# A change to a kernel

A Trainium2 kernel in Tile for eight cores. Each change is traced through the code before it is run; then its result is given, and at the end why.

## The reference

~~~python
import numpy as np
import jax
import jax.numpy as jnp
def _softmax(x, axis=-1):
    return jax.nn.softmax(x, axis=axis)
def _gelu(x):
    return jax.nn.gelu(x, approximate=True)
def _silu(x):
    return jax.nn.silu(x)
def _sigmoid(x):
    return jax.nn.sigmoid(x)
def _layernorm(x, axis=-1, eps=1e-05):
    m = jnp.mean(x, axis=axis, keepdims=True)
    v = jnp.var(x, axis=axis, keepdims=True)
    return (x - m) / jnp.sqrt(v + eps)
def _scatter_add(tgt, idx, src, axis=0):
    return tgt.at[idx].add(src)
def _segment_sum(src, seg, n):
    return jax.ops.segment_sum(src, seg, n)
kernel_name = 'mk_adj_resnorm_d1_adj_r2_5a28fe'
def setup_float32(seed: int=0):
    np.random.seed(seed)
    _w = jnp.asarray
    def _rec_inputs():
        import jax
        import jax.numpy as jnp
        _gk = jax.random.key(0)
        x = 7.22e-05 + 1 * jax.random.normal(jax.random.fold_in(_gk, 1), (128, 128, 512), jnp.float32)
        _a = jax.random.bernoulli(jax.random.fold_in(_gk, 2), 0.125, (128, 128, 128))
        _a = jnp.logical_or(_a, jnp.swapaxes(_a, -1, -2))
        _a = jnp.logical_or(_a, jnp.eye(128, dtype=bool))
        _af = _a.astype(jnp.float32)
        _af = _af * jax.random.uniform(jax.random.fold_in(_gk, 3), (128, 128, 128), jnp.float32, 0.05, 4.42607)
        adj = _af
        return (x, adj)
    x, adj = _rec_inputs()
    def _L0_gnn_setup():
        import jax, jax.numpy as jnp
        import numpy as np
        NUM_HEADS = 16
        key = jax.random.key(0)
        ks = jax.random.split(key, 7)
        B, N, D = (16, 256, 512)
        return {'x': jax.random.normal(ks[0], (B, N, D), dtype=jnp.float32), 'spatial_encoding': jax.random.normal(ks[1], (B, N, N), dtype=jnp.float32), 'edge_encoding': jax.random.normal(ks[2], (B, N, N), dtype=jnp.float32), 'Wq': jax.random.normal(ks[3], (D, D), dtype=jnp.float32) * D ** (-0.5), 'Wk': jax.random.normal(ks[4], (D, D), dtype=jnp.float32) * D ** (-0.5), 'Wv': jax.random.normal(ks[5], (D, D), dtype=jnp.float32) * D ** (-0.5), 'Wo': jax.random.normal(ks[6], (D, D), dtype=jnp.float32) * D ** (-0.5)}
    _L0_gnn_all = _L0_gnn_setup()
    _L0_gnn_in = {k: v for k, v in _L0_gnn_all.items() if k in ('Wq', 'Wk', 'Wv', 'Wo')}
    del _L0_gnn_all
    return {'x': x, 'adj': adj, 'L0_gnn_Wq': _L0_gnn_in['Wq'], 'L0_gnn_Wk': _L0_gnn_in['Wk'], 'L0_gnn_Wv': _L0_gnn_in['Wv'], 'L0_gnn_Wo': _L0_gnn_in['Wo']}
def reference_float32(x, adj, L0_gnn_Wq, L0_gnn_Wk, L0_gnn_Wv, L0_gnn_Wo):
    import jax
    import jax.numpy as jnp
    def _L0_gnn_ref(x, spatial_encoding, edge_encoding, Wq, Wk, Wv, Wo):
        import jax, jax.numpy as jnp
        import numpy as np
        NUM_HEADS = 16
        B, N, D = x.shape
        H = NUM_HEADS
        hd = D // H
        scale = D ** (-0.5)
        def split_heads(t):
            return t.reshape(B, N, H, hd).transpose(0, 2, 1, 3)
        q = split_heads(x @ Wq.T)
        k = split_heads(x @ Wk.T)
        v = split_heads(x @ Wv.T)
        bias = (spatial_encoding + edge_encoding)[:, None]
        a = jnp.einsum('bhnd,bhmd->bhnm', q, k) * scale + bias
        row_nonzero = jnp.any(a != 0, axis=-1, keepdims=True)
        a = jnp.where(row_nonzero, a, -jnp.inf)
        p = jax.nn.softmax(a, axis=-1)
        p = jnp.where(jnp.isnan(p), 0.0, p)
        o = jnp.einsum('bhnm,bhmd->bhnd', p, v)
        o = o.transpose(0, 2, 1, 3).reshape(B, N, D)
        return o @ Wo.T
    x = _layernorm(x + _L0_gnn_ref(x, adj, adj, L0_gnn_Wq, L0_gnn_Wk, L0_gnn_Wv, L0_gnn_Wo), axis=-1)
    return x
_drawn_inputs = setup_float32
def setup_float32(seed=0):
    import zlib
    import numpy as np
    out = dict(_drawn_inputs(seed))
    spreads = {}
    factors = {}
    for name, (base, spread) in spreads.items():
        noise = np.random.default_rng([zlib.crc32(name.encode()), seed]).standard_normal(out[name].shape)
        drawn = base * np.exp(spread * noise) if base else spread * noise
        out[name] = jnp.asarray(drawn.astype(out[name].dtype))
    for name, factor in factors.items():
        out[name] = (out[name] * factor).astype(out[name].dtype)
    return out
def setup_inputs():
    return {k: jnp.asarray(v).astype(jnp.bfloat16) for k, v in setup_float32(0).items()}
def reference(**inputs):
    out = reference_float32(**{k: v.astype(jnp.float32) for k, v in inputs.items()})
    return jax.tree.map(lambda v: v.astype(jnp.bfloat16), out)
~~~

## The kernel

This version passes the check below.

~~~python
from concourse import mybir, bass
from concourse.masks import make_identity
from concourse.libnrt import PhysicalAddress, get_dma_mask_from_physical, logical_to_physical_core_id
ACT = mybir.ActivationFunctionType
ALU = mybir.AluOpType
BF = mybir.dt.bfloat16
F32 = mybir.dt.float32
POOL, SP = mybir.EngineType.Pool, mybir.EngineType.SP
NB, N, D, H, HD = 16, 128, 512, 16, 32
XG = (1, 1, 2, 4, 8)
BIG = 1e30
def input_shard_spec():
    return {
        "x": (("core_a", "core_b", "hbm"), None, None),
        "adj": (("core_a", "core_b", "hbm"), None, None),
    }
def kernel(tc, ins, outs):
    nc = tc.nc
    out = outs[0]
    recv = nc.dram_tensor("recv_y", [8, NB, N, D], BF)
    with (
        tc.sbuf_pool(name="const", bufs=1) as const,
        tc.sbuf_pool(name="work", bufs=2) as work,
        tc.sbuf_pool(name="small", bufs=3) as small,
        tc.psum_pool(name="ps", bufs=1) as ps,
    ):
        wt = {k: const.tile([128, 4, D], BF, name=f"wt_{k}") for k in ("q", "k", "v", "o")}
        xT = [const.tile([128, 4, n * N], BF, name=f"xT{i}") for i, n in enumerate(XG)]
        x_sb = const.tile([128, NB, D], BF, name="x_sb")
        adj = const.tile([128, NB, N], BF, name="adj")
        xt_of = []
        for i, n in enumerate(XG):
            xt_of += [(xT[i], k) for k in range(n)]
        def load_xt(i):
            b0 = sum(XG[:i])
            nc.sync.dma_start_transpose(xT[i][:], ins["x"][b0:b0 + XG[i]].rearrange("b n d -> (b n) d"))
        def load_wt(k):
            nc.sync.dma_start_transpose(wt[k][:], ins[f"L0_gnn_W{k}"][:, :])
        def load_adj(lo, hi):
            nc.sync.dma_start(out=adj[:, lo:hi, :], in_=ins["adj"][lo:hi].rearrange("b n m -> n b m"))
        def load_x(lo, hi):
            nc.sync.dma_start(out=x_sb[:, lo:hi, :], in_=ins["x"][lo:hi].rearrange("b n d -> n b d"))
        load_xt(0)
        load_wt("q")
        load_wt("k")
        load_adj(0, 4)
        load_wt("v")
        load_xt(1)
        load_xt(2)
        load_wt("o")
        load_xt(3)
        load_x(0, 2)
        load_xt(4)
        load_adj(4, NB)
        load_x(2, NB)
        idf = const.tile([128, 128], F32, name="idf")
        make_identity(nc, idf[:])
        idb = const.tile([128, 128], BF, name="idb")
        nc.vector.tensor_copy(idb[:], idf[:])
        turn = [0]
        def psw(shape, dt, name):
            turn[0] += 1
            return ps.tile(shape, dt, name=name, tag=f"w{turn[0] % 3}")
        v_tiles = [const.tile([128, H, HD + 1], BF, name=f"v{k}") for k in range(2)]
        for v in v_tiles:
            nc.gpsimd.memset(v[:, :, HD:HD + 1], 1.0)
        proj = {}
        def project_qk(b, name):
            xt, i = xt_of[b]
            p = psw([128, 4, N], F32, "pp")
            for c in range(4):
                for dk in range(4):
                    nc.tensor.matmul(p[:, c, :], lhsT=wt[name][:, dk, c * 128:(c + 1) * 128], rhs=xt[:, dk, i * N:(i + 1) * N], start=dk == 0, stop=dk == 3)
            t = proj[name, b] = work.tile([128, 4, N], BF, name=f"{name}T")
            if name == "q":
                nc.scalar.mul(t[:], p[:], 0.5 * D ** -0.5)
            else:
                nc.scalar.copy(t[:], p[:])
        def project_v(b):
            xt, i = xt_of[b]
            p = psw([128, D], F32, "pp")
            for dk in range(4):
                nc.tensor.matmul(p[:], lhsT=xt[:, dk, i * N:(i + 1) * N], rhs=wt["v"][:, dk, :], start=dk == 0, stop=dk == 3)
            nc.scalar.copy(v_tiles[b % 2][:, :, 0:HD], p[:].rearrange("p (h d) -> p h d", h=H))
        mhalf = const.tile([128, 1], F32, name="mhalf")
        nc.gpsimd.memset(mhalf[:], -0.5)
        ys = {}
        def head(s):
            return 4 * (s % 4) + s // 4
        class Batch:
            def __init__(self, b):
                self.b = b
            def scores(self):
                qT, kT = proj["q", self.b], proj["k", self.b]
                self.S = [ps.tile([128, 4, N], F32, name=f"S{j}", tag=f"S{j}") for j in range(4)]
                for c in range(4):
                    for j in range(4):
                        r = slice(32 * j, 32 * j + 32)
                        nc.tensor.matmul(self.S[j][:, c, :], lhsT=qT[r, c, :], rhs=kT[r, c, :], start=True, stop=True, tile_position=(32 * j, 0))
                self.nm = small.tile([128, H], F32, name="nm")
                self.P = work.tile([128, H, N], BF, name="P")
                self.na = [None, None]
            def bias_max(self, lo, hi):
                for s in range(lo, hi):
                    if s % 8 == 0:
                        self.na[s // 8] = work.tile([128, 8, N], F32, name=f"na{s // 8}")
                    nc.vector.tensor_tensor_reduce(out=self.na[s // 8][:, s % 8, :], in0=self.S[s // 4][:, s % 4, :], in1=adj[:, self.b, :], scale=-2.0, scalar=3e38, op0=ALU.add, op1=ALU.min, accum_out=self.nm[:, s:s + 1])
            def shift(self, half, eng=None):
                na = self.na[half]
                (eng or nc.gpsimd).tensor_tensor(na[:], na[:], self.nm[:, 8 * half:8 * half + 8].unsqueeze(2).to_broadcast([128, 8, N]), op=ALU.subtract)
            def expo(self, half):
                nc.scalar.activation(self.P[:, 8 * half:8 * half + 8, :], self.na[half][:], ACT.Exp, scale=-1.0)
            def zero_rows(self):
                self.zb = small.tile([128, H], F32, name="zb")
                nc.gpsimd.tensor_scalar(self.zb[:], self.nm[:], 0.0, BIG, op0=ALU.is_equal, op1=ALU.mult)
            def p_transpose(self, half):
                if half == 0:
                    self.PT = work.tile([128, H, N], BF, name="PT")
                    self.o_sb = work.tile([128, H, HD], BF, name="o_sb")
                    self.po = [None, None]
                p = self.pt = psw([128, 8, N], BF, "ptp")
                for s in range(8):
                    nc.tensor.transpose(p[:, s, :], self.P[:, 8 * half + s, :], idb[:])
            def p_evict(self, half, copy):
                copy(self.PT[:, 8 * half:8 * half + 8, :], self.pt[:])
            def pv(self, half):
                v = v_tiles[self.b % 2]
                po = self.po[half] = psw([128, 8, HD + 1], F32, "po")
                for s in range(8):
                    nc.tensor.matmul(po[:, s, :], lhsT=self.PT[:, 8 * half + s, :], rhs=v[:, head(8 * half + s), :], start=True, stop=True)
            def norm_steps(self, half):
                t = small.tile([128, 8], F32, name="t")
                den = small.tile([128, 8], F32, name="den")
                def test():
                    nc.vector.scalar_tensor_tensor(t[:], self.po[half][:, :, HD], -127.998, self.zb[:, 8 * half:8 * half + 8], op0=ALU.add, op1=ALU.mult)
                def guard():
                    nc.vector.tensor_tensor(den[:], t[:], self.po[half][:, :, HD], op=ALU.max)
                def recip():
                    nc.vector.reciprocal(den[:], den[:])
                def scale():
                    ov = self.o_sb[:].rearrange("p (c j) d -> p j c d", j=4)
                    nc.vector.tensor_tensor(
                        ov[:, 2 * half:2 * half + 2], self.po[half][:, :, 0:HD].rearrange("p (j c) d -> p j c d", j=2),
                        den[:].rearrange("p (j c) -> p j c", j=2).unsqueeze(3).to_broadcast([128, 2, 4, HD]), op=ALU.mult)
                return [test, guard, recip, scale]
            def o_transpose(self):
                pt = self.ot = psw([128, 4, N], BF, "otp")
                of = self.o_sb[:].rearrange("p h d -> p (h d)")
                for c in range(4):
                    nc.tensor.transpose(pt[:, c, :], of[:, c * 128:(c + 1) * 128], idb[:])
            def o_evict(self):
                self.oT = work.tile([128, 4, N], BF, name="oT")
                nc.scalar.copy(self.oT[:], self.ot[:])
            def project_o(self, on_pe):
                self.on_pe = on_pe
                py = self.py = ps.tile([128, D], F32, name="py", tag="py", bufs=1)
                if on_pe:
                    nc.tensor.matmul(py[:], lhsT=idb[:], rhs=x_sb[:, self.b, :], start=True, stop=False)
                for c in range(4):
                    nc.tensor.matmul(py[:], lhsT=self.oT[:, c, :], rhs=wt["o"][:, c, :], start=c == 0 and not on_pe, stop=c == 3)
                self.z = py
            def z_evict(self):
                if not self.on_pe:
                    z = self.z = work.tile([128, D], F32, name="z", bufs=3)
                    nc.scalar.copy(z[:], self.py[:])
            def z_add(self):
                if not self.on_pe:
                    nc.gpsimd.tensor_tensor(self.z[:], self.z[:], x_sb[:, self.b, :], op=ALU.add)
            def stats(self):
                self.st = small.tile([128, 6], F32, name="st")
                nc.vector.bn_stats(self.st[:], self.z[:])
            def aggr(self):
                self.mv = small.tile([128, 2], F32, name="mv")
                nc.vector.bn_aggr(self.mv[:], self.st[:])
            def var_eps(self):
                self.ve = small.tile([128, 1], F32, name="ve")
                nc.vector.tensor_scalar_add(self.ve[:], self.mv[:, 1:2], 1e-5)
            def rstd(self):
                rs = self.rs = small.tile([128, 2], F32, name="rs")
                nc.gpsimd.tensor_tensor(rs[:, 0:1], self.ve[:], mhalf[:], op=ALU.pow)
                nc.gpsimd.tensor_scalar(rs[:, 1:2], self.mv[:, 0:1], -1.0, rs[:, 0:1], op0=ALU.mult, op1=ALU.mult)
            def apply(self):
                y = self.y = const.tile([128, D], BF, name=f"y{self.b}")
                nc.scalar.activation(y[:], self.z[:], ACT.Identity, bias=self.rs[:, 1:2], scale=self.rs[:, 0:1])
                ys[self.b] = y
        def send(cc, bs):
            for arm in tc.SwitchCoreId([POOL, SP], n=256):
                rank = arm.logical % 8
                root = logical_to_physical_core_id(arm.logical - rank, arm.node_id_4)
                if rank == 0:
                    if bs[0] == 0:
                        cc.wait_entry_barrier(synchronizes=[recv[:]])
                    total = sum(bin(get_dma_mask_from_physical(logical_to_physical_core_id(arm.logical + r, arm.node_id_4), root)).count("1") for r in range(1, 8))
                    for b in bs:
                        nc.sync.dma_start(out=out[b], in_=ys[b][:])
                        cc.wait_inc(cc.sems[b], total, acquire=[recv[:, b]])
                        nc.sync.dma_start(
                            out=out[:].rearrange("(r b) n d -> b r (n d)", b=NB)[b, 1:8].rearrange("r (q e) -> q r e", q=16),
                            in_=recv[:, b].rearrange("r n d -> r (n d)")[1:8].rearrange("r (q e) -> q r e", q=16),
                        )
                else:
                    pa = PhysicalAddress.from_phys(root, node_id=arm.node_id_4)
                    mask = get_dma_mask_from_physical(int(arm) % 128, root)
                    for b in bs:
                        cc.remote_dma(recv[rank, b], ys[b][:], remote_sem=cc.sems[b], pid=pa.pnc, routing_id=pa.rid, dma_engine_mask=mask)
        def period(p, cc):
            cur = Batch(p)
            B[p] = cur
            p1 = B.get(p - 1)
            p2 = B.get(p - 2)
            p3 = B.get(p - 3)
            p4 = B.get(p - 4)
            nxt = p + 1 < NB
            cur.scores()
            if p2:
                p2.o_transpose()
            cur.bias_max(0, 4)
            if p1:
                p1.p_transpose(0)
                p1.expo(1)
                p1.p_evict(0, nc.vector.tensor_copy)
            if p2:
                p2.o_evict()
            cur.bias_max(4, 8)
            cur.shift(0)
            if nxt:
                project_qk(p + 1, "q")
            if p1:
                p1.p_transpose(1)
                p1.p_evict(1, nc.scalar.copy)
            if nxt:
                project_qk(p + 1, "k")
            if p4:
                p4.apply()
            if p1:
                p1.pv(0)
                p1.pv(1)
            cur.bias_max(8, NB)
            cur.shift(1)
            cur.zero_rows()
            cur.expo(0)
            if p4:
                send(cc, [p - 4])
            if p2:
                p2.project_o(False)
                p2.z_evict()
                p2.z_add()
            if p3:
                p3.stats()
            n0, n1 = (p1.norm_steps(0), p1.norm_steps(1)) if p1 else ([], [])
            for k in range(4):
                if p1:
                    n0[k]()
                    n1[k]()
                if k == 0 and p3:
                    p3.aggr()
                if k == 1 and p3:
                    p3.var_eps()
            if p3:
                p3.rstd()
            project_v(p)
        def tail(cc):
            p15, p14, p13, p12 = (B[NB - k] for k in range(1, 5))
            p14.o_transpose()
            p14.o_evict()
            p15.p_transpose(0)
            p12.apply()
            p15.expo(1)
            p15.p_evict(0, nc.vector.tensor_copy)
            p14.project_o(True)
            p15.p_transpose(1)
            p15.p_evict(1, nc.scalar.copy)
            p13.stats()
            send(cc, [NB - 4])
            p13.aggr()
            p14.stats()
            p13.var_eps()
            p13.rstd()
            p14.aggr()
            p15.pv(0)
            p15.pv(1)
            p13.apply()
            p14.var_eps()
            p14.rstd()
            send(cc, [NB - 3])
            p14.apply()
            n0, n1 = p15.norm_steps(0), p15.norm_steps(1)
            for k in range(4):
                n0[k]()
                n1[k]()
            send(cc, [NB - 2])
            p15.o_transpose()
            p15.o_evict()
            p15.project_o(True)
            p15.stats()
            p15.aggr()
            p15.var_eps()
            p15.rstd()
            p15.apply()
            send(cc, [NB - 1])
        B = {}
        engines = {mybir.EngineType.PE, mybir.EngineType.DVE, mybir.EngineType.Activation, POOL}
        with tc.manual_schedule(engines=engines):
            project_qk(0, "q")
            project_qk(0, "k")
            for p in range(4):
                period(p, None)
            with tc.collective(replica_groups=[list(range(8))], shared_outs=[recv[:]], sems=NB) as cc:
                for p in range(4, NB):
                    period(p, cc)
                tail(cc)
~~~

## The check

Each version is built for the chip and then run in the instruction-level simulator with its race detector on. The run must end, and the outputs must be finite and agree with the reference within bounds. A version can fail by a data race, a semaphore race, a deadlock, NaN or inf, wrong values, a read of memory that it has not written, or a refusal by the build. The simulator fills memory that was never written with NaN and refuses most reads of bytes that still belong to an earlier tile. Tile gives a tile its slot at its first write; tiles of one tag take their slots in the order in which the code first writes them, while other ready work may be reordered; a deadlock over slots is found when the kernel is built. The race detector takes semaphore waits and drains, with what follows from them, as order. Queue order serves between TensorE's matmuls and transposes, except in the row-tile case below; on another engine it does not order a compute instruction's write after an earlier compute instruction's read, whatever the distance. It also counts as data races, when nothing orders them, two engines on one PSUM bank and 32-partition quadrant, reads included; two matmuls from different row tiles of one tiling mode into one bank and quadrant; and two Pool instructions in which different Q7 cores both read or both write the same 16 partitions, the cores being counted from each operand's start partition. A wait on an engine's compute instruction covers its earlier compute instructions. Most reads of SBUF or PSUM bytes last written under another tensor's name are refused, padding included.

## Change 1, to the kernel above

~~~diff
--- before.py
+++ after.py
@@ -9,6 +9,7 @@
 NB, N, D, H, HD = 16, 128, 512, 16, 32
 XG = (1, 1, 2, 4, 8)
 BIG = 1e30
+NL = 8
 def input_shard_spec():
     return {
         "x": (("core_a", "core_b", "hbm"), None, None),
@@ -40,16 +41,16 @@
             nc.sync.dma_start(out=adj[:, lo:hi, :], in_=ins["adj"][lo:hi].rearrange("b n m -> n b m"))
         def load_x(lo, hi):
             nc.sync.dma_start(out=x_sb[:, lo:hi, :], in_=ins["x"][lo:hi].rearrange("b n d -> n b d"))
-        load_xt(0)
+        nc.scalar.dma_start(out=x_sb[:, 0:1, :], in_=ins["x"][0:1].rearrange("b n d -> n b d"))
         load_wt("q")
         load_wt("k")
+        load_xt(1)
         load_adj(0, 4)
         load_wt("v")
-        load_xt(1)
         load_xt(2)
         load_wt("o")
         load_xt(3)
-        load_x(0, 2)
+        load_x(1, 2)
         load_xt(4)
         load_adj(4, NB)
         load_x(2, NB)
@@ -105,11 +106,11 @@
                     if s % 8 == 0:
                         self.na[s // 8] = work.tile([128, 8, N], F32, name=f"na{s // 8}")
                     nc.vector.tensor_tensor_reduce(out=self.na[s // 8][:, s % 8, :], in0=self.S[s // 4][:, s % 4, :], in1=adj[:, self.b, :], scale=-2.0, scalar=3e38, op0=ALU.add, op1=ALU.min, accum_out=self.nm[:, s:s + 1])
-            def shift(self, half, eng=None):
-                na = self.na[half]
-                (eng or nc.gpsimd).tensor_tensor(na[:], na[:], self.nm[:, 8 * half:8 * half + 8].unsqueeze(2).to_broadcast([128, 8, N]), op=ALU.subtract)
-            def expo(self, half):
-                nc.scalar.activation(self.P[:, 8 * half:8 * half + 8, :], self.na[half][:], ACT.Exp, scale=-1.0)
+            def shift(self, lo, hi, eng=None):
+                na = self.na[lo // 8][:, lo % 8:lo % 8 + hi - lo, :]
+                (eng or nc.gpsimd).tensor_tensor(na, na, self.nm[:, lo:hi].unsqueeze(2).to_broadcast([128, hi - lo, N]), op=ALU.subtract)
+            def expo(self, lo, hi):
+                nc.scalar.activation(self.P[:, lo:hi, :], self.na[lo // 8][:, lo % 8:lo % 8 + hi - lo, :], ACT.Exp, scale=-1.0)
             def zero_rows(self):
                 self.zb = small.tile([128, H], F32, name="zb")
                 nc.gpsimd.tensor_scalar(self.zb[:], self.nm[:], 0.0, BIG, op0=ALU.is_equal, op1=ALU.mult)
@@ -121,8 +122,8 @@
                 p = self.pt = psw([128, 8, N], BF, "ptp")
                 for s in range(8):
                     nc.tensor.transpose(p[:, s, :], self.P[:, 8 * half + s, :], idb[:])
-            def p_evict(self, half, copy):
-                copy(self.PT[:, 8 * half:8 * half + 8, :], self.pt[:])
+            def p_evict(self, half, copy, lo=0, hi=8):
+                copy(self.PT[:, 8 * half + lo:8 * half + hi, :], self.pt[:, lo:hi, :])
             def pv(self, half):
                 v = v_tiles[self.b % 2]
                 po = self.po[half] = psw([128, 8, HD + 1], F32, "po")
@@ -148,12 +149,16 @@
                 of = self.o_sb[:].rearrange("p h d -> p (h d)")
                 for c in range(4):
                     nc.tensor.transpose(pt[:, c, :], of[:, c * 128:(c + 1) * 128], idb[:])
-            def o_evict(self):
+            def o_evict(self, split=False):
                 self.oT = work.tile([128, 4, N], BF, name="oT")
-                nc.scalar.copy(self.oT[:], self.ot[:])
-            def project_o(self, on_pe):
+                if split:
+                    nc.vector.tensor_copy(self.oT[:, 0:2, :], self.ot[:, 0:2, :])
+                    nc.scalar.copy(self.oT[:, 2:4, :], self.ot[:, 2:4, :])
+                else:
+                    nc.scalar.copy(self.oT[:], self.ot[:])
+            def project_o(self, on_pe, tag="py"):
                 self.on_pe = on_pe
-                py = self.py = ps.tile([128, D], F32, name="py", tag="py", bufs=1)
+                py = self.py = ps.tile([128, D], F32, name="py", tag=tag)
                 if on_pe:
                     nc.tensor.matmul(py[:], lhsT=idb[:], rhs=x_sb[:, self.b, :], start=True, stop=False)
                 for c in range(4):
@@ -183,26 +188,33 @@
                 y = self.y = const.tile([128, D], BF, name=f"y{self.b}")
                 nc.scalar.activation(y[:], self.z[:], ACT.Identity, bias=self.rs[:, 1:2], scale=self.rs[:, 0:1])
                 ys[self.b] = y
+        land = const.tile([128, NL, 7, D], BF, name="land")
+        def landing(b):
+            return recv[1:8, b] if b < NB - NL else land[:, b - (NB - NL)]
         def send(cc, bs):
             for arm in tc.SwitchCoreId([POOL, SP], n=256):
                 rank = arm.logical % 8
                 root = logical_to_physical_core_id(arm.logical - rank, arm.node_id_4)
                 if rank == 0:
                     if bs[0] == 0:
-                        cc.wait_entry_barrier(synchronizes=[recv[:]])
+                        cc.wait_entry_barrier(synchronizes=[recv[:], land[:]])
                     total = sum(bin(get_dma_mask_from_physical(logical_to_physical_core_id(arm.logical + r, arm.node_id_4), root)).count("1") for r in range(1, 8))
                     for b in bs:
                         nc.sync.dma_start(out=out[b], in_=ys[b][:])
-                        cc.wait_inc(cc.sems[b], total, acquire=[recv[:, b]])
-                        nc.sync.dma_start(
-                            out=out[:].rearrange("(r b) n d -> b r (n d)", b=NB)[b, 1:8].rearrange("r (q e) -> q r e", q=16),
-                            in_=recv[:, b].rearrange("r n d -> r (n d)")[1:8].rearrange("r (q e) -> q r e", q=16),
-                        )
+                        cc.wait_inc(cc.sems[b], total, acquire=[landing(b)])
+                        rows = out[:].rearrange("(r b) n d -> b r n d", b=NB)[b, 1:8]
+                        if b < NB - NL:
+                            nc.sync.dma_start(
+                                out=rows.rearrange("r n d -> r (n d)").rearrange("r (q e) -> q r e", q=16),
+                                in_=landing(b).rearrange("r n d -> r (n d)").rearrange("r (q e) -> q r e", q=16),
+                            )
+                        else:
+                            nc.sync.dma_start(out=rows.rearrange("r n d -> n r d"), in_=landing(b))
                 else:
                     pa = PhysicalAddress.from_phys(root, node_id=arm.node_id_4)
                     mask = get_dma_mask_from_physical(int(arm) % 128, root)
                     for b in bs:
-                        cc.remote_dma(recv[rank, b], ys[b][:], remote_sem=cc.sems[b], pid=pa.pnc, routing_id=pa.rid, dma_engine_mask=mask)
+                        cc.remote_dma(recv[rank, b] if b < NB - NL else land[:, b - (NB - NL), rank - 1, :], ys[b][:], remote_sem=cc.sems[b], pid=pa.pnc, routing_id=pa.rid, dma_engine_mask=mask)
         def period(p, cc):
             cur = Batch(p)
             B[p] = cur
@@ -210,19 +222,22 @@
             p2 = B.get(p - 2)
             p3 = B.get(p - 3)
             p4 = B.get(p - 4)
-            nxt = p + 1 < NB
+            nxt = p + 1 < NB and p != 1
             cur.scores()
             if p2:
                 p2.o_transpose()
             cur.bias_max(0, 4)
+            if p == 1:
+                project_qk(p + 1, "q")
+                project_qk(p + 1, "k")
             if p1:
                 p1.p_transpose(0)
-                p1.expo(1)
+                p1.expo(8, 16)
                 p1.p_evict(0, nc.vector.tensor_copy)
             if p2:
                 p2.o_evict()
             cur.bias_max(4, 8)
-            cur.shift(0)
+            cur.shift(0, 8)
             if nxt:
                 project_qk(p + 1, "q")
             if p1:
@@ -236,9 +251,9 @@
                 p1.pv(0)
                 p1.pv(1)
             cur.bias_max(8, NB)
-            cur.shift(1)
+            cur.shift(8, 16)
             cur.zero_rows()
-            cur.expo(0)
+            cur.expo(0, 8)
             if p4:
                 send(cc, [p - 4])
             if p2:
@@ -259,53 +274,93 @@
             if p3:
                 p3.rstd()
             project_v(p)
-        def tail(cc):
-            p15, p14, p13, p12 = (B[NB - k] for k in range(1, 5))
-            p14.o_transpose()
-            p14.o_evict()
-            p15.p_transpose(0)
-            p12.apply()
-            p15.expo(1)
-            p15.p_evict(0, nc.vector.tensor_copy)
-            p14.project_o(True)
-            p15.p_transpose(1)
-            p15.p_evict(1, nc.scalar.copy)
-            p13.stats()
+        def last_period(cc):
+            cur = B[NB - 1] = Batch(NB - 1)
+            p1, p2, p3, p4 = (B[NB - k] for k in range(2, 6))
+            cur.scores()
+            p1.p_transpose(0)
+            cur.bias_max(0, 8)
+            p1.expo(8, 16)
+            p2.o_transpose()
+            p1.p_evict(0, nc.scalar.copy)
+            cur.shift(0, 8)
+            project_v(NB - 1)
+            p2.o_evict()
+            p1.p_transpose(1)
+            cur.bias_max(8, 16)
+            p4.apply()
+            cur.shift(8, 12)
+            cur.zero_rows()
+            cur.shift(12, 16, nc.vector)
+            p2.project_o(True)
+            p1.p_evict(1, nc.vector.tensor_copy)
+            cur.expo(0, 8)
+            send(cc, [NB - 5])
+            p1.pv(0)
+            p1.pv(1)
+            p3.stats()
+            cur.expo(8, 16)
+            cur.p_transpose(0)
+            p2.stats()
+            p3.aggr()
+            cur.p_evict(0, nc.vector.tensor_copy)
+            p3.var_eps()
+            p3.rstd()
+            p2.aggr()
+            cur.p_transpose(1)
+            n0, n1 = p1.norm_steps(0), p1.norm_steps(1)
+            n0[0]()
+            n1[0]()
+            p2.var_eps()
+            p2.rstd()
+            n0[1]()
+            n1[1]()
+            n0[2]()
+            n1[2]()
+            n0[3]()
+            n1[3]()
+            cur.p_evict(1, nc.vector.tensor_copy, 0, 4)
+            cur.p_evict(1, nc.scalar.copy, 4, 8)
+            p3.apply()
             send(cc, [NB - 4])
-            p13.aggr()
-            p14.stats()
-            p13.var_eps()
-            p13.rstd()
-            p14.aggr()
-            p15.pv(0)
-            p15.pv(1)
-            p13.apply()
-            p14.var_eps()
-            p14.rstd()
+            cur.pv(0)
+            p1.o_transpose()
+            cur.pv(1)
+            p1.o_evict()
+            p2.apply()
             send(cc, [NB - 3])
-            p14.apply()
-            n0, n1 = p15.norm_steps(0), p15.norm_steps(1)
+            p1.project_o(True, "S0")
+            n0, n1 = cur.norm_steps(0), cur.norm_steps(1)
             for k in range(4):
                 n0[k]()
                 n1[k]()
+            cur.o_transpose()
+            p1.stats()
+            cur.o_evict(True)
+            p1.aggr()
+            p1.var_eps()
+            p1.rstd()
+            cur.project_o(True, "S1")
+            p1.apply()
             send(cc, [NB - 2])
-            p15.o_transpose()
-            p15.o_evict()
-            p15.project_o(True)
-            p15.stats()
-            p15.aggr()
-            p15.var_eps()
-            p15.rstd()
-            p15.apply()
+            cur.stats()
+            cur.aggr()
+            cur.var_eps()
+            cur.rstd()
+            cur.apply()
             send(cc, [NB - 1])
         B = {}
         engines = {mybir.EngineType.PE, mybir.EngineType.DVE, mybir.EngineType.Activation, POOL}
         with tc.manual_schedule(engines=engines):
+            p = psw([128, 4, N], BF, "xtp")
+            for c in range(4):
+                nc.tensor.transpose(p[:, c, :], x_sb[:, 0, c * 128:(c + 1) * 128], idb[:])
+            nc.vector.tensor_copy(xT[0][:], p[:])
             project_qk(0, "q")
             project_qk(0, "k")
             for p in range(4):
                 period(p, None)
-            with tc.collective(replica_groups=[list(range(8))], shared_outs=[recv[:]], sems=NB) as cc:
-                for p in range(4, NB):
+            with tc.collective(replica_groups=[list(range(8))], shared_outs=[recv[:], land[:]], sems=NB) as cc:
+                for p in range(4, NB - 1):
                     period(p, cc)
-                tail(cc)
+                last_period(cc)
~~~

### Trace

1. Hunks in order.
- `NL = 8`: a count of batches.
- Load prologue: `load_xt(0)` goes, an ACT-queue DMA fills `x_sb[:, 0:1, :]`, `load_xt(1)` moves up, and `load_x(0, 2)` becomes `load_x(1, 2)`.
- `shift`/`expo` take score ranges `lo, hi` over `na`, `nm`, `P`.
- `p_evict` may copy part of a half.
- `o_evict(split)` shares one PSUM tile between DVE and ACT.
- `project_o` takes a tag, so `py` may live in S0 or S1.
- `land`, `[128, 8, 7, 512]` BF in SBUF, receives batches 8..15; `send` and `shared_outs` use it.
- `period`: q/k of batch 2 move earlier in period 1; range arguments.
- `tail` becomes `last_period`, replacing period 15 as well.
- Before batch 0, four PE transposes and a DVE copy make `xT[0]`.

2. Who writes `xT[0]` and `x_sb[:, 0]`? The DMA view "b n d -> n b d" puts node n on partitions, giving x_sb[n, 0, d]. `nc.tensor.transpose(p[:, c, :], x_sb[:, 0, c * 128:(c + 1) * 128], idb[:])` gives p[d', c, n] = x[n, 128c + d']. `project_qk` contracts `xt[:, dk, ...]` against `wt[name][:, dk, ...]`, hence d = 128·dk + partition, the same layout. Shapes match: p is `[128, 4, 128]` BF, 1 KiB in one bank, and `xT[0]` is `[128, 4, 128]`. `idb` is written earlier by `nc.vector.tensor_copy(idb[:], idf[:])`. `load_x(1, 2)` and `load_x(2, NB)` complete x_sb without overlap. `load_xt(1)` still has b0 = 1. The ACT DMA is a plain one, so the transposing DMAs all remain on SP and the two-stream corruption named by the Trainium skill's "DMA: Bandwidth & Descriptors" page does not arise.

3. Does the extra `psw` upset the three w tags? Sequence: xtp w1, q0 w2, k0 w0, q1 w1, k1 w2, v0 w0. Period 1: q2 w1, k2 w2, ptp(0,0) w0, ptp(0,1) w1, po w2, po w0, v1 w1. Each reuse follows an eviction issued earlier: w0 waits for the v0 copy on ACT, w1 for the q2 `mul`. ACT in period 1 runs q2, k2, expo(8,16), evict(1), expo(0,8) and the v1 copy; none waits on a later PE item. `qT`/`kT` of batch 2 take batch 0's slots, whose scores ran in period 0. `nxt` excludes p = 1, so q2/k2 are made once. In period 2, p = 2 makes batch 3 as usual.

4. Range arithmetic: shift(8, 16) gives na[1][:, 0:8], nm[:, 8:16]; shift(12, 16) gives na[1][:, 4:8], width 4; expo(8, 16) reads na[1][:, 0:8]. Pool writes heads 8..11 and DVE 12..15 of one tile, in disjoint bytes. Both follow `bias_max(8, 16)`, and expo follows both through Tile's dependencies. Operands are SBUF only, legal on both.

5. Is batch numbering in `last_period` right? p1..p4 = 14, 13, 12, 11. Period 14 did project_o(12), stats(11), apply(10), send 10. So 11 needs apply only, 12 needs stats onward, 13 needs o_transpose onward, 14 needs expo(8,16) onward, and all are present. Sends are 11, 12, 13, 14, 15, each after its `apply`. q15/k15 come from period 14, and `project_v(14)` ends it; `project_v(15)` writes v_tiles[1], last read by pv(13) in period 14.

6. Can PSUM slots in `last_period` cycle? Call the rotating tags a, b, c: ptp14/0 a, ot13 b, v15 c, ptp14/1 a, po14/0 b, po14/1 c, ptp15/0 a, ptp15/1 b, po15/0 c, ot14 a, po15/1 b, ot15 c. Releases: a by ACT evict(14,0); b by o_evict13; c by the v copy; a by DVE evict(14,1); b and c by batch 14's norm steps; a by DVE evict(15,0).
DVE runs evict(15,0), then norms of 14, then evict(15,1). The PE item ptp15/1 waits for norms of 14, which need only pv14, earlier on PE. ot14 needs o_sb14 from those norms, written before DVE blocks on anything later. po15/1 waits for both halves of evict(15,1). ot15 waits for o_sb15 and the norms of 15. No cycle.

7. ACT order: expo14, evict14/0, v copy, o_evict13, apply11, expo15(0,8), expo15(8,16), half evict, apply12, o_evict14, apply13, half o_evict15, apply14, apply15. Pool order: shifts, zero_rows, send 11, rstd12, rstd13, send 12, send 13, rstd14, send 14, rstd15, send 15. A send waiting for `apply` waits on ACT items whose rstd is earlier on Pool; apply13 follows o_evict14, which needs PE and DVE only. apply14 follows o_evict15, which needs norms of 15 and no later Pool work. This closes without a deadlock.

8. Small and work tags. `rs`, three slots: 11, 12, 13 live, and 14 takes 11's after apply11. `st`/`mv`/`ve` follow the same order. `t`/`den` appear twice for 14 and twice for 15 on DVE in order. `o_sb15` is made at p_transpose(15,0) before o_sb14 is written, but slots go at first write, 14 first. PT15 and P15 take batch 13's slots, whose readers ended in period 14. oT15 takes oT13's after project_o(13).

9. Do split evictions collide in a bank? `pt[:, 0:4]` on DVE and `pt[:, 4:8]` on ACT share one bank and all quadrants, and `ot` likewise. The Trainium skill's "PSUM — Partial Sum Buffer" page makes even read against read an error. Tile's bank tracker, however, serialises any same-bank pair of two engines within a tensor, and each pair is one tile. No conflict remains.

10. `project_o(True, "S0")`: `[128, 512]` F32 is 2 KiB, as S0 is. Pool `bufs=1` makes dropping the explicit bufs harmless; eight tags, eight banks. S0/S1 of batch 15 were last read in `bias_max(0, 8)`. The group starts with the identity matmul `start=True`, and the others have `start=c == 0 and not on_pe` false. py of 13 replaces batch 12's, evicted in period 14. `stats` and `apply` may both read PSUM and are data-ordered.

11. Landing indices. b = 8 gives land[:, 0], b = 15 gives land[:, 7]; ranks 1..7 write column rank − 1, shape `[128, 512]` as `ys[b]`. Root reads `[128, 7, 512]` into "r n d -> n r d", the same shape, with r = rank. For b < 8, recv[1:8, b] becomes `[16, 7, 4096]` on both sides as before. Each batch has its own semaphore, and `total` still sums the masks that `remote_dma` uses. `acquire=[landing(b)]` precedes the read; land columns of one batch are all written by the seven remote cores, so no byte read is unwritten.

12. Does a transpose meet remote writes into SBUF? The Trainium skill's "Debugging Trainium Hangs" page asks for a cycle of cores or SEngines. All `remote_dma` writes go toward rank 0's core, which issues none here, so these writes alone form no cycle of cores. The entry barrier names `land[:]` too. How the collective object treats an SBUF tile is in lines not printed.

13. Space: land adds 57,344 bytes per partition. Const was about 72.5 KiB (wt, xT, x_sb and y at 16 KiB each, adj 4 KiB, small rest) and work about 46 KiB; near 175 KiB in all, well below 208 KiB.

14. Weighing: no fault found. The riskiest new access is root's read of `land[:, b - 8]`, closed by `cc.wait_inc(cc.sems[b], total, acquire=[landing(b)])`, with the split bank reads next, closed by Tile's serialisation. The forecast is that the version passes; the doubt left is how the builder handles an SBUF tile as a shared output.

Verdict before the run: it passes the check (chance of passing: 82 in 100).

### Result

The version passed the check.

## Why change 1 passed

A near version gave wrong values:

~~~text
AssertionError: relative error 4.398780e-02 > 2e-2
assert 0.043987795858142165 < 0.02
~~~

From that version to this one:

~~~diff
--- before.py
+++ after.py
@@ -279,6 +279,4 @@
             p1, p2, p3, p4 = (B[NB - k] for k in range(2, 6))
             cur.scores()
-            p3.z_add()
-            p4.rstd()
             p1.p_transpose(0)
             cur.bias_max(0, 8)
~~~

The seam between `period(NB - 2, cc)` and `last_period` could break most easily: work in flight must be finished exactly once. In period 14, `p2` is batch 12 and runs `project_o(False)`, `z_evict()` and `z_add()`; `p3` is batch 11 and runs `stats` through `rstd`. In `last_period`, `p3` is batch 12 and `p4` batch 11. The passing text therefore resumes with `p3.stats()` and `p4.apply()`.

The near version also calls `p3.z_add()` and `p4.rstd()`. `z_add` is in place, `nc.gpsimd.tensor_tensor(self.z[:], self.z[:], x_sb[:, self.b, :], op=ALU.add)`, so batch 12 becomes o + 2x before `p3.stats()`. Layer norm removes a common scale but not the changed ratio of o to x. The result is finite and wrong in one batch of 16 on each core, and the message is a relative error of 4.398780e-02 against 2e-2. The message names no batch and the error by batch was not run, but of the two lines that differ only `p3.z_add()` changes a value that is later read. `p4.rstd()` only recomputes the same values from `ve` and `mv` into a new `rs` tile, so by the code it changes no output (alone, it was not run).

The deciding rule comes from the code: an in-place accumulation is not idempotent. Simulator passes leave the chip's behaviour open.

The trace in hindsight. The forecast was right. Step 5 decided it: "12 needs stats onward" and "11 needs apply only" are the exact handover that the near version violates, though its list of period 14's work leaves out `z_add(12)` and `rstd(11)`. Step 13 is false in "about 72.5 KiB": the named const tiles make 72,516 bytes before padding, about 70.8 KiB. The space conclusion stands. Step 4 is false in calling 8..11 and 12..15 heads: they are score slots, and `head(s)` makes them heads 2, 6, 10, 14 and 3, 7, 11, 15; the bytes are disjoint all the same. Step 12 closed only the cycle of cores formed by the `remote_dma` writes and left the SEngine cycle unargued. Its last sentence, and the closing doubt in step 14, rested on lines not printed; the result settles that the builder and simulator accept `land` as a shared output.

To carry over. When the last trip of a software-pipelined loop is rewritten by hand, list for each batch in flight which stages the previous trip already ran, and check that no in-place add such as `z_add` is repeated.
